# A change to a kernel

A Trainium2 kernel in raw Bass. Each change is traced through the code before it is run; then its result is given, and at the end why.

## The inputs

From the reference program:

~~~python
kernel_name = 'mk_conv_seq_d2_conv_nchw128_3ca195'
~~~

The reference program's inputs, by name, type and shape:

~~~text
x: float32 [32, 128, 56, 56]
L0_conv_dw_kernel: float32 [128, 1, 7, 7]
L0_conv_dw_bias: float32 [128]
L0_conv_ln_gamma: float32 [128]
L0_conv_ln_beta: float32 [128]
L0_conv_Wg: float32 [128, 8]
L0_conv_bg: float32 [8]
L0_conv_W1: float32 [8, 128, 512]
L0_conv_b1: float32 [8, 512]
L0_conv_W2: float32 [8, 512, 128]
L0_conv_b2: float32 [8, 128]
L0_conv_layer_scale: float32 [128, 1, 1]
L1_conv_w1: float32 [8, 128]
L1_conv_b1: float32 [8]
L1_conv_g1: float32 [8]
L1_conv_be1: float32 [8]
L1_conv_m1: float32 [8]
L1_conv_v1: float32 [8]
L1_conv_wh: float32 [128, 8]
L1_conv_bh: float32 [128]
L1_conv_ww: float32 [128, 8]
L1_conv_bw: float32 [128]
L1_conv_wc: float32 [128, 128, 3, 3]
L1_conv_bc: float32 [128]
L1_conv_g2: float32 [128]
L1_conv_be2: float32 [128]
L1_conv_m2: float32 [128]
L1_conv_v2: float32 [128]
~~~

## The kernel

This version passes the check below. Parts that the changes do not touch are left out, as marked.

~~~python
from contextlib import ExitStack
import itertools
import concourse.bass as bass
from concourse import mybir
F32 = mybir.dt.float32
BF16 = mybir.dt.bfloat16
U32 = mybir.dt.uint32
I32 = mybir.dt.int32
U16 = mybir.dt.uint16
ALU = mybir.AluOpType
ACT = mybir.ActivationFunctionType
AX_X = mybir.AxisListType.X
C = 128
# ... lines 14 to 22 left out
CHK = 7
NCHK = KT // CHK
BLOCKS = 4
LN_EPS = 1e-6
BN_EPS = 1e-5
# ... lines 28 to 33 stand in the diff
FIRST_BLOCK = 1 + CLASSES
LEAST_BLOCKS = FIRST_BLOCK + 784
ROWS = 128 * (LEAST_BLOCKS + CLASSES)
FIRST_PART = 13
def plan(n_images):
# ... lines 39 to 41 left out
    blocks = (cap + E * 127) // 128
    assert (TILES - 1) * BLOCKS < blocks <= TILES * BLOCKS and tokens == 784 * 128
    return dict(N=n_images, T=tokens, CAP=cap, PR=pairs, J=pairs * KT, LAST=blocks - (TILES - 1) * BLOCKS)
class Steps:
    def __init__(self, eng, sem, per_round):
        self.eng, self.sem, self.per_round, self.base, self.k = eng, sem, per_round, 0, 0
    def round(self, n):
        assert self.k in (0, self.per_round), (self.k, self.per_round)
        self.base, self.k = n * self.per_round, 0
    def done(self, ins):
        self.k += 1
        ins.then_inc(self.sem, 1)
        self.eng.wait_ge(self.sem, self.base + self.k)
def column(v):
    return v.rearrange("(c o) -> c o", o=1)
def row(v, partitions):
    return v.rearrange("(a c) -> a c", a=1).to_broadcast([partitions, v.shape[0]])
def set_identity(pool, ident, sem):
    pool.memset(ident, 0.0).then_inc(sem, 1)
# ... lines 61 to 63 left out
def conv_norm_phase(nc, s, x, dw_kernel, dw_bias, bands, conv, xn, ln_gamma, ln_beta, Wg, bg, logits):
    N, PR = s["N"], s["PR"]
# ... lines 66 to 69 left out
    BW = NBLK * W
# ... lines 71 to 76 left out
    XB, HB, RB, IB, SETS = 3, 3, 4, 4, 4
    LAG = 3
    XW = C + E
    CC = CHK * C
# ... lines 81 to 85 left out
    with ExitStack() as ctx:
        sb = lambda name, shape, dt=F32: ctx.enter_context(nc.sbuf_tensor(name, shape, dt))
        sem = lambda name: ctx.enter_context(nc.semaphore(name))
# ... lines 89 to 94 left out
        rows = [sb(f"rows{b}", [128, 2, BW]) for b in range(RB)]
# ... lines 96 to 117 left out
        rows_out = [sem(f"rows_out{b}") for b in range(RB)]
        pix_in = [sem(f"pix_in{b}") for b in range(IB)]
        turned, squared = sem("turned"), sem("squared")
# ... lines 121 to 130 left out
        def backwards(b):
            whole = hank[b][:]
            return bass.AP(whole.tensor, whole.offset + H - 1, [[whole.ap[0][0], TALL], [H, KS], [-1, H]])
        def half_stored(eng, hf):
            for b in range(RB):
                eng.wait_ge(rows_out[b], 32 * (NPAIR // RB) * (hf + 1))
        @block.sync
        def _(sp):
# ... lines 139 to 161 left out
            def load_pix(m):
# ... lines 163 to 166 left out
                if m >= IB:
                    sp.wait_ge(turned, (m - IB + 1) * 3)
# ... lines 169 to 209 left out
        def _(dve):
# ... lines 211 to 228 left out
            def make_hat(m):
# ... lines 230 to 240 left out
                for j in range(CHK):
                    done = dve.scalar_tensor_tensor(hat[q][:, j, :], tile(m, j)[:, 0:C], rstd[q][:, j:j + 1], gamma_r[:],
                                                    ALU.mult, ALU.mult)
                    if j % 3 == 2 or j == CHK - 1:
                        done.then_inc(hat_ready, 1)
# ... lines 246 to 251 left out
        def _(act):
# ... lines 253 to 258 left out
            def copy_out(t):
                hf, i = divmod(t, NPAIR)
                act.wait_ge(conv_done, t + 1)
                if t >= RB:
                    act.wait_ge(rows_out[t % RB], 32 * (t // RB))
# ... lines 264 to 267 left out
            def store(t):
                hf, i = divmod(t, NPAIR)
                act.wait_ge(rows_ready, t + 1)
                for blk in range(2):
                    act.dma_start(conv[hf, i * 2:i * 2 + 2, :, blk * BW:(blk + 1) * BW].rearrange("c h x -> h c x"),
                                  rows[t % RB][blk * TWO:blk * TWO + H, :, :]).then_inc(rows_out[t % RB], 16)
            def square(m):
# ... lines 275 to 279 left out
                for j in range(CHK):
                    if j % 3 == 0:
                        act.wait_ge(turned, m * 3 + j // 3 + 1)
# ... lines 283 to 303 left out
        def _(pe):
# ... lines 305 to 320 left out
            def chunk(m):
                pe.wait_ge(pix_in[m % IB], 32 * (m // IB + 1))
                strips = pix[m % IB][:].rearrange("c s h w -> c (s h w)")
                for j in range(CHK):
# ... lines 325 to 327 left out
                    if j % 3 == 2 or j == CHK - 1:
                        last.then_inc(turned, 1)
# ... lines 330 to 339 left out
            for i in range(NPAIR):
                conv_pair(NPAIR + i)
                if 0 <= i - LAG < PER_HALF:
                    if i == LAG:
                        pe.wait_ge(rows_ready, NPAIR)
                    chunk(i - LAG)
            for m in range(PER_HALF, CHUNKS):
                chunk(m)
# ... lines 348 to 360 stand in the diff
        self.chunks_scattered = sem("chunks_scattered")
    def load(self, pool, n):
        g, ch = divmod(n, NCHK)
        i = n % self.STAGED
        pool.dma_start(self.chunk[i][:].rearrange("p k c -> p (k c)"),
                       self.xn[g * 128:(g + 1) * 128, ch * CHK * C:(ch + 1) * CHK * C]).then_inc(self.chunk_in[i], 16)
    def landed(self, pool, n):
        turn, i = divmod(n, self.DOUBLED)
        pool.wait_ge(self.scattered[i], (turn + 1) * CHK * 16)
        pool.sem_inc(self.chunks_scattered, 1)
    def put(self, pool, n, limit):
        i, d = n % self.STAGED, n % self.DOUBLED
# ... lines 373 to 379 stand in the diff
        for j in range(CHK):
            at = j * self.chunks + n
            pool.indirect_dma_start(
                out=self.xy[:, :], out_offset=bass.IndirectOffsetOnAxis(ap=self.slots[:, at:at + 1], axis=0),
                in_=self.twice[d][:, j, :, :].rearrange("p h c -> p (h c)"), in_offset=None,
                bounds_check=limit, oob_is_err=False).then_inc(self.scattered[d], 16)
        if n:
            self.landed(pool, n - 1)
class Picks:
    def __init__(self, nc, ctx, s, gates):
        sb = lambda name, shape, dt=F32: ctx.enter_context(nc.sbuf_tensor(name, shape, dt))
# ... lines 391 to 396 stand in the diff
        self.w1_sb = [sb(f"w1_sb{e}", [C, NH * 128]) for e in range(E)]
        self.b1_rows, self.b2_rows, self.scale_col = sb("b1_rows", [E * NH, 128]), sb("b2_rows", [E, C]), sb("scale_col", [C, 1])
        self.b1_cols, self.b2_cols, self.beta_e = sb("b1_cols", [128, E * NH]), sb("b2_cols", [C, E]), sb("beta_e", [C, 1])
        self.ident = sb("ident_e", [128, 128])
class Tables:
    def __init__(self, nc, ctx, s):
        sb = lambda name, shape, dt: ctx.enter_context(nc.sbuf_tensor(name, shape, dt))
        self.where = sb("where", [128, POSITIONS, 2, E], U32)
        self.chunks = sb("chunks_of_tile", [128, TILES, E], U32)
def class_of(a, b):
    return a * E - a * (a - 1) // 2 + b - a
def route_phase(nc, s, logits, xy, slots, picks, tables, experts, scatter, ln_beta, W1, b1, b2, layer_scale):
    PR, J, CAP = s["PR"], s["J"], s["CAP"]
# ... lines 410 to 412 left out
    GR = PR * NCHK
    ALL = CLASSES + 1
    G0, G1 = FIRST_PART, GR - FIRST_PART
    SUM_GROUPS = [(c, min(c + 4, ALL)) for c in range(0, ALL, 4)]
    RANK_GROUPS = [(c, min(c + 5, ALL)) for c in range(0, ALL, 5)]
# ... lines 418 to 421 left out
    MARKS = GR // STEP
    EDGE = E * MARKS
    assert MARKS * STEP == GR
    with ExitStack() as ctx:
        sb = lambda name, shape, dt=F32: ctx.enter_context(nc.sbuf_tensor(name, shape, dt))
        sem = lambda name: ctx.enter_context(nc.semaphore(name))
        area = sb("area", [128, 3 * E * J])
        prio = area[:, 0:E * J].rearrange("p (e j) -> p e j", e=E)
        temp = area[:, E * J:2 * E * J]
        late = area[:, 2 * E * J:3 * E * J].bitcast(BF16)
# ... lines 432 to 437 stand in the diff
        tie = by_chunk(both[:, 0:E * J].rearrange("p (e j) -> p e j", e=E))
        kept = by_chunk(both[:, E * J:2 * E * J].rearrange("p (e j) -> p e j", e=E))
        temp_b = temp.bitcast(BF16)
        junk = temp_b[:, E * J:2 * E * J].rearrange("p (e j) -> p e j", e=E)
        ahead = by_chunk(temp_b[:, 0:E * J].rearrange("p (e j) -> p e j", e=E))
# ... lines 443 to 450 stand in the diff
            experts.w1_sb, experts.b1_rows, experts.b2_rows, experts.scale_col, experts.b1_cols, experts.b2_cols, experts.beta_e,
            experts.ident)
# ... lines 453 to 456 left out
        keep_on, early_on = sb("keep_on", [128, ALL, GR + 1], BF16), sb("early_on", [128, ALL, G0 + 1], BF16)
        junk_f = late[:, 0:E * J].bitcast(F32)
# ... lines 459 to 465 stand in the diff
        block_in, starts, one_c = (sb(n, [128, ALL]) for n in ("block_in", "starts", "one_c"))
        vacant_i = sb("vacant_i", [128, CLASSES], I32)
# ... lines 468 to 470 left out
        rows_c = sb("rows_c", [128, ALL])
        spent = both.bitcast(F32)
        fresh, done_by, shift = (spent[:, i * E * EDGE:(i + 1) * E * EDGE].rearrange("p (e i) -> p e i", e=E) for i in range(3))
        free = area[:, ALL * J // 2:]
# ... lines 475 to 498 left out
        tails_set, table_set, table_out, zeroed = map(sem, ("tails_set", "table_set", "table_out", "zeroed"))
# ... lines 500 to 505 left out
        def by_token(t):
            return t.unsqueeze(1).to_broadcast([128, E, J])
# ... lines 508 to 512 left out
        def clear_tails(eng, c0, c1):
            for a in range(c0, c1, 9):
                at = [eng.alloc_register(f"tail{next(numbers)}") for c in range(a, a + 9)]
                eng.reg_load(at, tails_u[0:1, a:a + 9])
                for r in at:
                    eng.dma_start(xy[bass.ds(eng.snap(r, donate=True, min_val=0, max_val=ROWS - 128), 128), :], zeros[:]
                                  ).then_inc(zeroed, 16)
        @block.sync
        def _(sp):
# ... lines 522 to 528 stand in the diff
            sp.dma_start(beta_e[:], column(ln_beta)).then_inc(bias_in, 16)
            sp.dma_start(scale_col[:], layer_scale.rearrange("c a b -> c (a b)")).then_inc(bias_in, 16)
            for e in range(E):
                sp.dma_start(w1_sb[e][:], W1[e]).then_inc(w1_in, 16)
            sp.wait_ge(zeroed, 48)
            sp.wait_ge(tails_set, 1)
            clear_tails(sp, 0, CLASSES // 2)
            sp.wait_ge(zeroed, 48 + 16 * CLASSES)
        @block.gpsimd
        def _(pool):
            step = Steps(pool, pool_step, 10 ** 6)
            do = step.done
            pool.memset(zeros[:], 0.0).then_inc(zeros_set, 1)
            set_identity(pool, ident[:], ident_set)
            pool.memset(ones[:], 1.0)
            for h in range(GROUPS):
                pool.memset(enough[:, h * EG:h * EG + EV], float(CAP))
                pool.memset(enough[:, h * EG + EV:(h + 1) * EG], float(2 * CAP - 128 * J))
# ... lines 547 to 551 left out
            pool.affine_select(out=below_b[:], in_=below_b[:], compare_op=ALU.is_gt, fill=0.0, base=0,
# ... lines 553 to 581 left out
            pool.wait_ge(zeroed, 48 + 16 * CLASSES)
# ... lines 583 to 586 left out
        def _(act):
            act.wait_ge(exp_ask, 1)
            act.activation(top[1], top[1], ACT.Exp).then_inc(exp_done, 1)
# ... lines 590 to 605 left out
            act.wait_ge(zeroed, 48)
# ... lines 607 to 614 left out
        def _(pe):
# ... lines 616 to 618 left out
            pe.transpose(extra[:, 0, 128:128 + E], b2_rows[:], ident[0:E, 0:E]).then_inc(bias_turned, 1)
# ... lines 620 to 652 left out
            def class_ranks(i):
                c0, c1 = RANK_GROUPS[i]
# ... lines 655 to 666 left out
        def _(dve):
            own = Steps(dve, dve_step, 10 ** 6)
            do = own.done
            def fold(out, of, op, temp, n, parts=1):
                half, quarter = (temp[:, a * n:b * n].rearrange("p (e j) -> p e j", j=n) for a, b in ((0, 4), (4, 6)))
                for i in range(parts):
                    lo, hi = 4 * i // parts, 4 * (i + 1) // parts
# ... lines 674 to 686 left out
            dve.tensor_tensor(top[1], top[1], top[0], ALU.subtract).then_inc(exp_ask, 1)
# ... lines 688 to 729 left out
            prio_k, pick0_k = by_chunk(prio), by_chunk(pick[0])
# ... lines 731 to 755 left out
            do(dve.tensor_tensor(kept, kept, taken, ALU.add))
            def bits(out, of, temp):
                do(dve.tensor_tensor(temp[:, 0:4], of[:, 0:4], of[:, 4:8], ALU.add))
                do(dve.tensor_tensor(temp[:, 4:6], temp[:, 0:2], temp[:, 2:4], ALU.add))
                do(dve.tensor_tensor(out, temp[:, 4], temp[:, 5], ALU.add))
            bits(code, kept, taken)
            codes = [2 ** a + (2 ** b if b > a else 0) for a in range(E) for b in range(a, E)] + [0]
            for c0, c1 in SUM_GROUPS:
                for c in range(c0, c1):
                    last = dve.tensor_scalar(flags[:, c], code, float(codes[c]), None, ALU.is_equal)
                last.then_inc(flags_set, 1)
            def place_classes(bank, before, c0, c1, g0, g1):
                G = g1 - g0
                ranks = bank[:, 0:(c1 - c0) * G].rearrange("p (c g) -> p c g", g=G)
                do(dve.tensor_tensor(ranks, ranks, before, ALU.add))
                for c in range(c0, c1):
                    do(dve.copy_predicated(place[:, :, g0:g1], flags[:, c, :, g0:g1].bitcast(U16),
                                           ranks[:, c - c0, :].unsqueeze(1).to_broadcast([128, CHK, G])))
                dve.sem_inc(placed, 1)
            def rank_within(g0, g1):
                for d in range(1, CHK):
                    out = inner[:, 1:, g0:g1] if d == 1 else same[:, 0:CHK - d, g0:g1]
                    do(dve.tensor_tensor(out, code[:, d:, g0:g1], code[:, 0:CHK - d, g0:g1], ALU.is_equal))
                    if d > 1:
# ... lines 780 to 785 stand in the diff
            rank_within(0, GR)
            dve.wait_ge(sums_copied, len(SUM_GROUPS))
            do(dve.tensor_scalar(blocks_c[:], rows_c[:, 0:CLASSES], 1.0 / 128, 127.0 / 128 - 0.5 + 1.0 / 256, ALU.mult, ALU.add))
# ... lines 789 to 792 left out
            dve.tensor_scalar(some[:], blocks_c[:], 0.0, None, ALU.is_gt)
            do(dve.scalar_tensor_tensor(tail_block[:], blocks_c[:], -1.0, block_at, ALU.add, ALU.add))
            do(dve.tensor_tensor(tail_block[:], tail_block[:], vacant[:], ALU.subtract))
# ... lines 796 to 798 left out
            do(dve.tensor_scalar(starts[:], block_in[:], 128.0, None, ALU.mult))
            dve.tensor_copy(run[:, :, 0], starts[:])
            dve.tensor_copy(early_run[:, :, 0], starts[:])
# ... lines 802 to 813 stand in the diff
            whole_part(marks[:, :, 1:MARKS])
            do(dve.tensor_tensor(marks[:, :, MARKS], block_at, blocks_c[:], ALU.add))
            for e in range(E):
# ... lines 817 to 822 left out
            do(dve.tensor_tensor(fresh, seen[:, :, E:], seen[:, :, 0:EDGE], ALU.subtract))
            do(dve.tensor_tensor_scan(flat(done_by), flat(edge_on[:]), flat(fresh), 0.0, ALU.mult, ALU.add))
            do(dve.tensor_tensor(shift, seen[:, :, E:], done_by, ALU.subtract))
            dve.tensor_copy(origin[:], shift[:, :, 0])
            last_i = E * EDGE - 1
            do(dve.tensor_tensor(flat(fresh)[:, 0:last_i], flat(shift)[:, 1:], flat(shift)[:, 0:last_i], ALU.subtract))
            for h in range(2):
                do(dve.tensor_scalar(rank[:, h, :], done_by[:, :, EDGE - 1], rank_base[:, h:h + 1], None, ALU.add))
            for h in range(2):
                for e in range(E):
                    at = rank[:, h, e:e + 1]
                    dve.scalar_tensor_tensor((shift, sieve)[h][:, e, :], done_by[:, e, :], at, fresh[:, e, :], ALU.is_le, ALU.mult,
                                             accum_out=moved[:, h, e:e + 1])
                    last = dve.tensor_scalar(sieve_n[:, h * E + e, :], done_by[:, e, E - 1::E], at, 0.0, ALU.is_le, ALU.add,
# ... lines 837 to 839 left out
            do(dve.tensor_tensor(address[:], address[:], origin[:].unsqueeze(1).to_broadcast([128, 2, E]), ALU.add))
# ... lines 841 to 845 left out
            do(dve.tensor_scalar(chunks_f[:], chunks_f[:], 1.0, float(GR), ALU.add, ALU.min))
            do(dve.tensor_scalar(used[:], used[:], -1.0, 1.0, ALU.mult, ALU.add))
            do(dve.tensor_tensor(used[:], used[:], dump[:].unsqueeze(1).to_broadcast([128, 2, E]), ALU.mult))
            dve.tensor_tensor(where_rows[:, :, 1, :], address[:], used[:], ALU.add).then_inc(table_set, 1)
            for i, (c0, c1) in enumerate(RANK_GROUPS):
                dve.wait_ge(class_lower, 2 + i)
                place_classes(low_bank[i % len(low_bank)], run[:, c0:c1, G0:GR], c0, c1, G0, GR)
            dve.wait_ge(placed, 1 + NRG)
            set_slots(G0, GR)
            dve.wait_ge(table_out, 64)
            dve.tensor_reduce(tables.chunks[0:1, :, :], chunks_row[0:1, :, :].rearrange("p (q j) e -> p q e j", j=BLOCKS),
                              AX_X, ALU.max)
# ... lines 858 to 864 stand in the diff
    with ExitStack() as ctx:
# ... lines 866 to 877 stand in the diff
        yt = [sb(f"yt{h}", [C, NT]) for h in range(2)]
        xt_ps = [ctx.enter_context(nc.psum_tensor(f"xt_ps{h}", [128, 512], F32)) for h in range(2)]
        hid_ps = [ctx.enter_context(nc.psum_tensor(f"hid_ps{f}", [128, 512], F32)) for f in range(NH)]
        y_ps = ctx.enter_context(nc.psum_tensor("y_ps", [128, 512], F32))
        back_ps = ctx.enter_context(nc.psum_tensor("back_ps", [128, BLOCKS, C], F32))
        w2_in = sem("w2_in")
        tile_in = [sem(f"tile_in{i}") for i in range(RING)]
        tile_out = [sem(f"tile_out{i}") for i in range(RING)]
        turned, xt_ready = sem("turned_e"), sem("xt_ready")
        hid_done, hid_ready = sem("hid_done"), sem("hid_ready")
        y_done, yt_ready = sem("y_done"), sem("yt_ready")
        back_done, out_ready = sem("back_done"), sem("out_ready")
# ... lines 890 to 901 left out
        def _(pool):
            limit = pool.to_reg(ROWS - 1)
            for n in range(EARLY, PR * NCHK):
                scatter.put(pool, n, limit)
            scatter.landed(pool, PR * NCHK - 1)
        @block.sync
        def _(sp):
# ... lines 909 to 911 left out
            def addresses(q, e, way, blocks):
                regs = [sp.alloc_register(f"row{next(numbers)}") for k in range(blocks)]
                sp.reg_load(regs, tables.where[0:1, bass.ds(q * BLOCKS, blocks), way, e])
                return [sp.snap(r, donate=True, min_val=0, max_val=2 * ROWS - 256 + 1) for r in regs]
# ... lines 916 to 922 stand in the diff
                for k in range(blocks):
                    sp.dma_start(rows_in[i][:, k, :], halves[bass.ds(at[k], 256), :].rearrange("(p h) c -> p h c", h=2)[:, 0, :]
                                 ).then_inc(tile_in[i], 16)
            def store(t, e, q, blocks):
                i = e % RING
# ... lines 928 to 934 stand in the diff
            def turn(t, e, q, first, last, before_last):
                if not (last and e + AHEAD >= E):
                    wraps = e + AHEAD >= E
                    load(t + AHEAD, (e + AHEAD) % E, q + wraps, first and not wraps,
                         LAST if last or before_last and wraps else BLOCKS)
                store(t, e, q, LAST if last else BLOCKS)
            rounds(sp, turn)
            for i in range(RING):
                sp.wait_ge(tile_out[i], 16 * (BLOCKS * (TILES - 1) + LAST))
        @block.tensor
        def _(pe):
            def rows_to_columns(t, e, q, fresh, blocks):
                pe.wait_ge(tile_in[e], q * (16 * BLOCKS) + 16 * blocks)
# ... lines 948 to 954 stand in the diff
                for f in range(NH):
                    if not fresh:
                        pe.wait_ge(hid_ready, t * NH + f - NH + 1)
# ... lines 958 to 969 left out
            def columns_to_rows(t, e, fresh, blocks):
                pe.wait_ge(yt_ready, t + 1)
                if not fresh:
                    pe.wait_ge(out_ready, t)
                for k in range(blocks):
                    last = pe.transpose(back_ps[:, k, :], yt[e % 2][:, k * 128:(k + 1) * 128], ident[:])
                last.then_inc(back_done, 1)
            rows_to_columns(0, 0, 0, True, BLOCKS)
            def turn(t, e, q, first, last, before_last):
                blocks = LAST if last else BLOCKS
# ... lines 980 to 994 left out
        def _(act):
            def turn(t, e, q, first, last, before_last):
                cols = (LAST if last else BLOCKS) * 128
                for f in range(NH):
                    if f == 0 and not (first and e < 2):
# ... lines 1000 to 1005 left out
        def _(dve):
            def columns(t, e, fresh, cols):
                dve.wait_ge(turned, t + 1)
                if not fresh:
                    dve.wait_ge(hid_done, t * NH - NH)
                dve.tensor_copy(xt[e % 2][:, 0:cols], xt_ps[e % 2][:, 0:cols]).then_inc(xt_ready, 1)
# ... lines 1012 to 1016 left out
                                  ALU.add, ALU.mult).then_inc(yt_ready, 1)
            def result(t, e, q, fresh, blocks):
# ... lines 1019 to 1040 stand in the diff
                wraps = e + 1 == E
                if not (last and wraps):
                    columns(t + 1, (e + 1) % E, first and e == 0, (LAST if last or before_last and wraps else BLOCKS) * 128)
                if not (first and e < 1):
# ... lines 1045 to 1052 stand in the diff
            result(end - 2, E - 2, TILES - 1, False, LAST)
            result(end - 1, E - 1, TILES - 1, False, LAST)
def output_phase(nc, s, x, xn, xy, ln_beta, slots, gates, logits, out, p):
    PR, N = s["PR"], s["N"]
    CC = CHK * C
# ... lines 1058 to 1068 left out
    with ExitStack() as ctx:
        sb = lambda name, shape, dt=F32: ctx.enter_context(nc.sbuf_tensor(name, shape, dt))
        sem = lambda name: ctx.enter_context(nc.semaphore(name))
        ident = sb("ident_o", [128, 128])
# ... lines 1073 to 1076 left out
        small = {n: sb("small_" + n, [RED, 1]) for n in ("b1", "g1", "be1", "m1", "v1")}
        eps, beta_c = sb("eps_o", [128, 1]), sb("beta_o", [C, 1])
        s2, shift2, tmp2 = sb("s2", [C, 1]), sb("shift2", [C, 1]), sb("tmp2", [C, 1])
# ... lines 1080 to 1088 stand in the diff
        padded = [sb(f"padded{b}", [C, 2, H + 2, PW]) for b in range(2)]
        quarter = sb("quarter", [C, 2, H, 4])
        pool_t = sb("pool_t", [C, 2, H])
# ... lines 1092 to 1122 left out
        def _(sp):
            sp.dma_start(wc_rows, p["wc"].rearrange("o c kh kw -> o (c kh kw)")).then_inc(const_in, 16)
# ... lines 1125 to 1129 left out
            def load_z(g, ch, first):
                if not first:
                    sp.wait_ge(tp_done, (g - 1) * NCHK + ch + 1)
                sp.dma_start(z[ch], xn[bass.ds(g * 128, 128), ch * CC:(ch + 1) * CC]).then_inc(xn_in[ch], 16)
            def load_x(g, b):
                sp.dma_start(summed[b][:].rearrange("c (n q) -> c n q", n=2),
                             x_v[:, bass.ds(g * 2, 2), :]).then_inc(x_in[b], 16)
# ... lines 1137 to 1150 left out
        def _(pool):
# ... lines 1152 to 1156 left out
            def set_index(n, slot):
                pool.tensor_tensor(index[slot][:], slots[:].rearrange("p (k g) -> p k g", k=CHK)[:, :, n],
                                   zero[:].to_broadcast([128, CHK]), ALU.add).then_inc(index_set, 1)
# ... lines 1160 to 1182 left out
        def _(pe):
# ... lines 1184 to 1186 left out
            for t in range(9):
                if t >= 1:
                    pe.wait_ge(const_copied, t)
                pe.transpose(cpre[:, 0:C], wc_v[:, t, :], ident[:]).then_inc(const_turned, 1)
# ... lines 1191 to 1193 left out
            pe.transpose(cpre[0:RED, 256:384], ww_rows[:], ident[:]).then_inc(const_turned, 1)
# ... lines 1195 to 1208 left out
            def body(g, b, first, last_pair, first_prev=False):
# ... lines 1210 to 1215 left out
                for ch in range(NCHK):
# ... lines 1217 to 1226 left out
                    if ch in LAST_CHUNK:
                        bank(img, i)
                        bank(img, i + 1)
                        at = g * 2 + img
                        pe.wait_ge(pooled_ready, at + 1)
                        pe.matmul(ap[0:RED, 0:A], w1_t[:], pooled[:], start=True, stop=True).then_inc(att1_done, 1)
                        bank(img, i + 2)
                        pe.wait_ge(att_ready, at + 1)
# ... lines 1235 to 1251 left out
        def _(act):
# ... lines 1253 to 1257 left out
            def conv_out(g, b, i, fresh):
# ... lines 1259 to 1266 left out
                act.dma_start(out_v[:, bass.ds(g * 2 + img, 1), hb * HB * W:(hb + 1) * HB * W],
                              outb[o][:].unsqueeze(1)).then_inc(out_done[o], 16)
            def weights(at):
                act.wait_ge(att2_done, at + 1)
# ... lines 1271 to 1295 left out
            for o in range(OUTS):
                act.wait_ge(out_done[o], 16 * (PR * NB // OUTS))
        @block.vector
        def _(dve):
# ... lines 1300 to 1312 left out
            own = Steps(dve, const_step, 10 ** 6)
            do = own.done
            do(dve.reciprocal(tmp2[:], tmp2[:]))
            do(dve.tensor_tensor(s2[:], vec["g2"][:], tmp2[:], ALU.mult))
            do(dve.tensor_tensor(shift2[:], vec["bc"][:], vec["m2"][:], ALU.subtract))
            do(dve.scalar_tensor_tensor(shift2[:], shift2[:], s2[:, 0:1], vec["be2"][:], ALU.mult, ALU.add))
            do(dve.reciprocal(tmp1[:], tmp1[:]))
            do(dve.tensor_tensor(s1[:], small["g1"][:], tmp1[:], ALU.mult))
            do(dve.tensor_tensor(shift1[:], small["b1"][:], small["m1"][:], ALU.subtract))
            dve.scalar_tensor_tensor(shift1[:], shift1[:], s1[:, 0:1], small["be1"][:], ALU.mult, ALU.add).then_inc(const_ready, 1)
            dve.wait_ge(const_ready, 1)
            dve.wait_ge(margins_set, 1)
            steps = Steps(dve, dve_step, 7)
            def sums(g, ch):
# ... lines 1327 to 1337 stand in the diff
            def add(g, b, ch):
                n, q = g * NCHK + ch, (b + ch) % 2
                dve.wait_ge(tp_done, n + 1)
                if ch == 0:
                    dve.wait_ge(x_in[b], (g - b) * 8 + 16)
                part = summed[b][:, ch * CC:(ch + 1) * CC].rearrange("c (t k) -> c k t", k=CHK)
                dve.scalar_tensor_tensor(part, tp[q][:, 0:CC].rearrange("c (k t) -> c k t", k=CHK), beta_c[:, 0:1], part,
                                         ALU.add, ALU.add).then_inc(added, 1)
            def attend(g, b, img, last):
                at = g * 2 + img
                image = summed[b][:, img * HW:(img + 1) * HW]
                steps.round(at)
                dve.tensor_reduce(quarter[:, 0].rearrange("c h q -> c (h q)"),
                                  image.rearrange("c (a r) -> c a r", r=W // 4), AX_X, ALU.add)
                steps.done(dve.tensor_reduce(quarter[:, 1], image.rearrange("c (q r w) -> c w q r", q=4, w=W), AX_X, ALU.add))
                full, halfw, quart = 1.0 / W, 2.0 / W, 4.0 / W
                steps.done(dve.tensor_tensor(pool_t[:], quarter[:, :, :, 2], quarter[:, :, :, 3], ALU.add))
                steps.done(dve.tensor_scalar(pool_t[:], pool_t[:], full, None, ALU.mult))
                steps.done(dve.scalar_tensor_tensor(pool_t[:], quarter[:, :, :, 1], full + halfw, pool_t[:], ALU.mult, ALU.add))
                dve.scalar_tensor_tensor(pooled[:].rearrange("c (d h) -> c d h", d=2), quarter[:, :, :, 0],
                                         full + halfw + quart, pool_t[:], ALU.mult, ALU.add).then_inc(pooled_ready, 1)
                dve.wait_ge(att1_done, at + 1)
                steps.done(dve.tensor_scalar(att[0][:], ap[0:RED, 0:A], s1[:, 0:1], shift1[:, 0:1], ALU.mult, ALU.add))
                steps.done(dve.tensor_scalar(att[1][:], att[0][:], 3.0, 0.0, ALU.add, ALU.max))
                steps.done(dve.tensor_scalar(att[1][:], att[1][:], 6.0, 1.0 / 6.0, ALU.min, ALU.mult))
# ... lines 1363 to 1365 left out
                dve.wait_ge(weigh_ready, at + 1)
                inner = padded[b][:, img, 1:1 + H, 1:1 + W]
                a_h = weigh[:, 0:H].unsqueeze(2).to_broadcast([C, H, W])
                a_w = weigh[:, H:A].unsqueeze(1).to_broadcast([C, H, W])
                dve.tensor_tensor(inner, image.rearrange("c (h w) -> c h w", h=H), a_w, ALU.mult).then_inc(half_scaled, 1)
                dve.wait_ge(half_scaled, at + 1)
                dve.tensor_tensor(inner, inner, a_h, ALU.mult).then_inc(scaled, 1)
            def body(g, b, first, last_pair):
                for ch in range(NCHK):
                    if first and ch == 0 or (ch - 1) % NCHK not in LAST_CHUNK:
# ... lines 1376 to 1381 left out
def build(nc, x, dw_kernel, dw_bias, ln_gamma, ln_beta, Wg, bg, W1, b1, W2, b2, layer_scale,
          w1, ab1, g1, be1, m1, v1, wh, bh, ww, bw, wc, bc, g2, be2, m2, v2, out):
# ... lines 1384 to 1390 stand in the diff
        conv_norm_phase(nc, s, x, dw_kernel, dw_bias, bands, conv, xn, ln_gamma, ln_beta, Wg, bg, logits)
        slots = ctx.enter_context(nc.sbuf_tensor("slots", [128, s["J"]], U32))
# ... lines 1393 to 1399 stand in the diff
                      g2=g2, be2=be2, m2=m2, v2=v2)
        output_phase(nc, s, x, xn, xy, ln_beta, slots, gates, logits, out, params)
_INS = ["x"] + ["L0_conv_" + n for n in ("dw_kernel", "dw_bias", "ln_gamma", "ln_beta", "Wg", "bg", "W1", "b1", "W2", "b2", "layer_scale")] \
    + ["L1_conv_" + n for n in ("w1", "b1", "g1", "be1", "m1", "v1", "wh", "bh", "ww", "bw", "wc", "bc", "g2", "be2", "m2", "v2")]
def kernel(**inputs):
# ... lines 1405 to 1410 left out
    for name in _INS:
        a = _np.ascontiguousarray(inputs[name])
        arrays[f"in_{name}_dram"] = a
        args.append(nc.dram_tensor(f"in_{name}_dram", a.shape, _mybir.dt.from_np(a.dtype), kind="ExternalInput").ap())
    shape = inputs["x"].shape
    args.append(nc.dram_tensor("out_dram", shape, _mybir.dt.float32, kind="ExternalOutput").ap())
# ... lines 1417 to 1419 left out
~~~

## The check

Each version is built for the chip and then run in the instruction-level simulator with its race detector on. The run must end, and the outputs must be finite and agree with the reference within bounds. A version can fail by a data race, a semaphore race, a deadlock, NaN or inf, wrong values, a read of memory that it has not written, or a refusal by the build. The simulator fills memory that was never written with NaN and refuses most reads of bytes that still belong to an earlier tile.

## Change 1, to the kernel above

~~~diff
--- before.py
+++ after.py
@@ -28,6 +28,8 @@
 SEARCH_STEPS = 24
 EARLY = 6
 CLASSES = E * (E + 1) // 2
+HALF = C + 1
+FAR_KEY = 512.0
 TILES = 33
 POSITIONS = TILES * BLOCKS
 POSITIONS_USED = 130
@@ -348,13 +350,14 @@
 class Scatter:
     STAGED = 2
     DOUBLED = 2
-    def __init__(self, nc, ctx, s, xn, xy, slots):
+    def __init__(self, nc, ctx, s, xn, xy, slots, gates, masks):
         sb = lambda name, shape, dt=F32: ctx.enter_context(nc.sbuf_tensor(name, shape, dt))
         sem = lambda name: ctx.enter_context(nc.semaphore(name))
         self.xn, self.xy, self.slots = xn, xy, slots
+        self.gates, self.masks = (t[:].rearrange("p h (k g) -> p k h g", k=CHK) for t in (gates, masks))
         self.chunks = s["PR"] * NCHK
         self.chunk = [sb(f"chunk{i}", [128, CHK, C]) for i in range(self.STAGED)]
-        self.twice = [sb(f"twice{i}", [128, CHK, 2, C]) for i in range(self.DOUBLED)]
+        self.twice = [sb(f"twice{i}", [128, CHK, 2, HALF]) for i in range(self.DOUBLED)]
         self.chunk_in = [sem(f"chunk_in{i}") for i in range(self.STAGED)]
         self.copied = sem("copied")
         self.scattered = [sem(f"scattered{i}") for i in range(self.DOUBLED)]
@@ -373,7 +376,11 @@
         pool.wait_ge(self.chunk_in[i], (n // self.STAGED + 1) * 16)
         if n >= self.DOUBLED:
             pool.wait_ge(self.scattered[d], (n // self.DOUBLED) * CHK * 16)
-        pool.tensor_copy(self.twice[d][:], self.chunk[i][:].unsqueeze(2).to_broadcast([128, CHK, 2, C])).then_inc(self.copied, 1)
+        pool.tensor_copy(self.twice[d][:, :, :, C], self.gates[:, :, :, n])
+        for h in range(2):
+            last = pool.tensor_tensor(self.twice[d][:, :, h, 0:C], self.chunk[i][:],
+                                      self.masks[:, :, h, n].unsqueeze(2).to_broadcast([128, CHK, C]), ALU.mult)
+        last.then_inc(self.copied, 1)
         pool.wait_ge(self.copied, n + 1)
         if n + self.STAGED < self.chunks:
             self.load(pool, n + self.STAGED)
@@ -391,6 +398,7 @@
         J = s["J"]
         self.top = [gates[:, c, :] for c in range(2)]
         self.code, self.code0 = (sb(n, [128, J], BF16) for n in ("code", "code0"))
+        self.masks = sb("masks", [128, 2, J], BF16)
 class Experts:
     def __init__(self, nc, ctx):
         sb = lambda name, shape, dt=F32: ctx.enter_context(nc.sbuf_tensor(name, shape, dt))
@@ -432,6 +440,7 @@
         pick = [late[:, c * E * J:(c + 1) * E * J].rearrange("p (e j) -> p e j", e=E) for c in (1, 0)]
         whole = area[:].bitcast(BF16)
         assert ALL * J <= 5 * E * J
+        ahead_free = whole[:, ALL * J:ALL * J + 3 * J]
         flags = whole[:, 0:ALL * J].rearrange("p (c k g) -> p c k g", c=ALL, k=CHK)
         both = logits[:].rearrange("p e j -> p (e j)").bitcast(BF16)
         by_chunk = lambda t: t.rearrange("p e (k g) -> p e k g", k=CHK)
@@ -443,8 +452,11 @@
         taken = by_chunk(temp_b[:, E * J:2 * E * J].rearrange("p (e j) -> p e j", e=E))
         top = picks.top
         code, code0 = (t[:].rearrange("p (k g) -> p k g", k=CHK) for t in (picks.code, picks.code0))
+        top_k, masks_k = ([t.rearrange("p (k g) -> p k g", k=CHK) for t in u] for u in (picks.top, [picks.masks[:, h, :] for h in range(2)]))
         slots_k = slots[:].rearrange("p (k g) -> p k g", k=CHK)
         first, rel = (sb(n, [128, J]) for n in ("first", "rel"))
+        code1, key0, key1 = (ahead_free[:, i * J:(i + 1) * J].rearrange("p (k g) -> p k g", k=CHK) for i in range(3))
+        weight0 = both[:, 6 * J:8 * J].bitcast(F32).rearrange("p (k g) -> p k g", k=CHK)
         place = first[:].rearrange("p (k g) -> p k g", k=CHK)
         same, inner = (rel[:].bitcast(BF16)[:, i * J:(i + 1) * J].rearrange("p (k g) -> p k g", k=CHK) for i in range(2))
         w1_sb, b1_rows, b2_rows, scale_col, b1_cols, b2_cols, beta_e, ident = (
@@ -459,7 +471,7 @@
         tie_run = junk_f[:, 0:E * (GR + 1)].rearrange("p (e g) -> p e g", e=E)
         tie_from = junk_f[:, E * (GR + 1):E * (2 * GR + 1)].rearrange("p (e g) -> p e g", e=E)
         run, early_run = sb("run", [128, ALL, GR + 1]), sb("early_run", [128, ALL, G0 + 1])
-        zeros = sb("zeros", [128, 2 * C])
+        zeros = sb("zeros", [128, 2 * HALF])
         rows_i = sb("rows_i", [128, 1], I32)
         blocks_c, tail_block, some, vacant = (
             sb(n, [128, CLASSES]) for n in ("blocks_c", "tail_block", "some", "vacant"))
@@ -522,7 +534,7 @@
             sp.wait_ge(zeros_set, 1)
             for r0, r1 in ((0, FIRST_BLOCK), (LEAST_BLOCKS, ROWS // 128)):
                 sp.dma_start(xy[r0 * 128:r1 * 128, :].rearrange("(a p) c -> p a c", p=128),
-                             zeros[:].unsqueeze(1).to_broadcast([128, r1 - r0, 2 * C])).then_inc(zeroed, 16)
+                             zeros[:].unsqueeze(1).to_broadcast([128, r1 - r0, 2 * HALF])).then_inc(zeroed, 16)
             sp.dma_start(xy[ROWS:ROWS + 1, :], zeros[0:1, :]).then_inc(zeroed, 16)
             sp.dma_start(b1_rows[:], b1.rearrange("e (q f) -> (e q) f", q=NH)).then_inc(bias_in, 16)
             sp.dma_start(b2_rows[:], b2).then_inc(bias_in, 16)
@@ -780,6 +792,25 @@
                         do(dve.tensor_tensor(inner[:, d:, g0:g1], inner[:, d:, g0:g1], same[:, 0:CHK - d, g0:g1], ALU.add))
             def set_slots(g0, g1):
                 do(dve.tensor_tensor(slots_k[:, :, g0:g1], place[:, :, g0:g1], inner[:, :, g0:g1], ALU.add))
+            def find_gates(g0, g1):
+                ones_of, all_of = tie[:, :, :, g0:g1], kept[:, :, :, g0:g1]
+                do(dve.tensor_tensor(ones_of, pick0_k[:, :, :, g0:g1], all_of, ALU.mult))
+                bits(code0[:, :, g0:g1], ones_of, ones_of)
+                c0, c1, k0, k1, w0 = code0[:, :, g0:g1], code1[:, :, g0:g1], key0[:, :, g0:g1], key1[:, :, g0:g1], weight0[:, :, g0:g1]
+                lo, hi = (top_k[h][:, :, g0:g1] for h in range(2))
+                do(dve.tensor_tensor(c1, code[:, :, g0:g1], c0, ALU.subtract))
+                dve.tensor_scalar(k0, c0, 0.0, FAR_KEY, ALU.is_equal, ALU.mult)
+                do(dve.tensor_scalar(k1, c1, 0.0, FAR_KEY, ALU.is_equal, ALU.mult))
+                dve.tensor_tensor(k0, k0, c0, ALU.add)
+                do(dve.tensor_tensor(k1, k1, c1, ALU.add))
+                dve.tensor_tensor(k0, k1, k0, ALU.is_lt)
+                do(dve.scalar_tensor_tensor(w0, c0, 0.0, lo, ALU.is_gt, ALU.mult))
+                dve.tensor_copy(lo, w0)
+                do(dve.scalar_tensor_tensor(hi, c1, 0.0, hi, ALU.is_gt, ALU.mult))
+                do(dve.copy_predicated(lo, k0.bitcast(U16), hi))
+                do(dve.copy_predicated(hi, k0.bitcast(U16), w0))
+                for h in range(2):
+                    do(dve.tensor_scalar(masks_k[h][:, :, g0:g1], top_k[h][:, :, g0:g1], 0.0, None, ALU.is_gt))
             def whole_part(t):
                 do(dve.tensor_scalar(t, t, MAGIC, None, ALU.add))
                 do(dve.tensor_scalar(t, t, MAGIC, None, ALU.subtract))
@@ -802,12 +833,12 @@
             do(dve.tensor_copy(early_run[:, :, 1:], run[:, :, 1:G0 + 1]))
             do(dve.tensor_tensor_scan(flat(early_run[:]), flat(early_on[:]), flat(early_run[:]), 0.0, ALU.mult, ALU.add))
             dve.wait_ge(class_lower, 1)
+            find_gates(0, G0)
             place_classes(early_bank, early_run[:, :, 0:G0], 0, ALL, 0, G0)
             dve.wait_ge(placed, 1)
             set_slots(0, G0)
             dve.sem_inc(early_set, 1)
-            do(dve.tensor_tensor(tie, pick0_k, kept, ALU.mult))
-            bits(code0, tie, tie)
+            find_gates(G0, GR)
             do(dve.tensor_tensor_scan(flat(run[:]), flat(keep_on[:]), flat(run[:]), 0.0, ALU.mult, ALU.add))
             dve.tensor_copy(marks[:, :, 0], block_at)
             do(dve.tensor_scalar(marks[:, :, 1:MARKS], run[:, 0:CLASSES, STEP:GR:STEP], 1.0 / 128, -0.5 + 1.0 / 256, ALU.mult, ALU.add))
@@ -858,7 +889,6 @@
 def expert_phase(nc, s, xy, picks, gates, tables, experts, scatter, W2):
     PR, J, LAST = s["PR"], s["J"], s["LAST"]
     NT = BLOCKS * 128
-    FAR_KEY = 512.0
     RING = E
     AHEAD = 5
     chunks_scattered = scatter.chunks_scattered
@@ -866,12 +896,9 @@
         sb = lambda name, shape, dt=F32: ctx.enter_context(nc.sbuf_tensor(name, shape, dt))
         sem = lambda name: ctx.enter_context(nc.semaphore(name))
         halves = xy.rearrange("r (h c) -> (r h) c", h=2)
-        code1, key0, key1, swap = (sb(n, [128, J], BF16) for n in ("code1", "key0", "key1", "swap"))
-        weight0 = sb("weight0", [128, J])
-        gate_step = sem("gate_step")
         w1_sb, b1_cols, b2_cols, scale_col, ident = experts.w1_sb, experts.b1_cols, experts.b2_cols, experts.scale_col, experts.ident
         w2_sb = [sb(f"w2_sb{e}", [128, NH, C]) for e in range(E)]
-        rows_in = [sb(f"rows_in{i}", [128, BLOCKS, C]) for i in range(RING)]
+        rows_in = [sb(f"rows_in{i}", [128, BLOCKS, HALF]) for i in range(RING)]
         rows_out = [sb(f"rows_out{i}", [128, BLOCKS, C]) for i in range(RING)]
         xt = [sb(f"xt{h}", [C, NT]) for h in range(2)]
         hid = [sb(f"hid{h}", [128, NH, NT]) for h in range(2)]
@@ -916,7 +943,7 @@
             def load(t, e, q, fresh, blocks):
                 i = e % RING
                 if not fresh:
-                    sp.wait_ge(turned, t - RING + 1)
+                    sp.wait_ge(out_ready, t - RING + 1)
                 at = addresses(q, e, 0, blocks)
                 sp.wait_ge(chunks_scattered, sp.value_load(tables.chunks[0:1, bass.ds(q, 1), e:e + 1].rearrange("p q e -> p (q e)"),
                                                            min_val=1, max_val=PR * NCHK))
@@ -928,7 +955,7 @@
                 sp.wait_ge(out_ready, t + 1)
                 at = addresses(q, e, 1, blocks)
                 for k in range(blocks):
-                    sp.dma_start(halves[bass.ds(at[k], 256), :].rearrange("(p h) c -> p h c", h=2)[:, 0, :], rows_out[i][:, k, :]
+                    sp.dma_start(halves[bass.ds(at[k], 256), :].rearrange("(p h) c -> p h c", h=2)[:, 0, 0:C], rows_out[i][:, k, :]
                                  ).then_inc(tile_out[i], 16)
             for e in range(AHEAD):
                 load(e, e, 0, True, BLOCKS)
@@ -948,7 +975,7 @@
                 if not fresh:
                     pe.wait_ge(xt_ready, t - 1)
                 for k in range(blocks):
-                    last = pe.transpose(xt_ps[e % 2][:, k * 128:(k + 1) * 128], rows_in[e][:, k, :], ident[:])
+                    last = pe.transpose(xt_ps[e % 2][:, k * 128:(k + 1) * 128], rows_in[e][:, k, 0:C], ident[:])
                 last.then_inc(turned, 1)
             def up(t, e, fresh, cols):
                 pe.wait_ge(xt_ready, t + 1)
@@ -1019,22 +1046,9 @@
                 dve.wait_ge(back_done, t + 1)
                 if not fresh:
                     dve.wait_ge(tile_out[e], q * (16 * BLOCKS))
-                dve.tensor_copy(rows_out[e][:, 0:blocks, :], back_ps[:, 0:blocks, :]).then_inc(out_ready, 1)
-            def split_gates():
-                own = Steps(dve, gate_step, 10 ** 6)
-                do = own.done
-                code, code0 = picks.code, picks.code0
-                do(dve.tensor_tensor(code1[:], code[:], code0[:], ALU.subtract))
-                dve.tensor_scalar(key0[:], code0[:], 0.0, FAR_KEY, ALU.is_equal, ALU.mult)
-                do(dve.tensor_scalar(key1[:], code1[:], 0.0, FAR_KEY, ALU.is_equal, ALU.mult))
-                dve.tensor_tensor(key0[:], key0[:], code0[:], ALU.add)
-                do(dve.tensor_tensor(key1[:], key1[:], code1[:], ALU.add))
-                dve.tensor_tensor(swap[:], key1[:], key0[:], ALU.is_lt)
-                do(dve.scalar_tensor_tensor(weight0[:], code0[:], 0.0, gates[:, 0, :], ALU.is_gt, ALU.mult))
-                dve.tensor_copy(gates[:, 0, :], weight0[:])
-                do(dve.scalar_tensor_tensor(gates[:, 1, :], code1[:], 0.0, gates[:, 1, :], ALU.is_gt, ALU.mult))
-                do(dve.copy_predicated(gates[:, 0, :], swap[:].bitcast(U16), gates[:, 1, :]))
-                do(dve.copy_predicated(gates[:, 1, :], swap[:].bitcast(U16), weight0[:]))
+                for k in range(blocks):
+                    last = dve.tensor_scalar(rows_out[e][:, k, :], back_ps[:, k, :], rows_in[e][:, k, C:HALF], None, ALU.mult)
+                last.then_inc(out_ready, 1)
             columns(0, 0, True, NT)
             def turn(t, e, q, first, last, before_last):
                 blocks = LAST if last else BLOCKS
@@ -1045,8 +1059,6 @@
                     scale(t - 1, (e - 1) % E, first and e <= 2, (blocks if e >= 1 else BLOCKS) * 128)
                 if not (first and e < 2):
                     result(t - 2, (e - 2) % E, q - (1 if e < 2 else 0), first, blocks if e >= 2 else BLOCKS)
-                if first and e == 4:
-                    split_gates()
             rounds(dve, turn)
             end = TILES * E
             scale(end - 1, E - 1, False, LAST * 128)
@@ -1080,9 +1092,10 @@
         s1, shift1, tmp1 = sb("s1", [RED, 1]), sb("shift1", [RED, 1]), sb("tmp1", [RED, 1])
         zero = sb("zero_o", [128, 1], U32)
         index = [sb(f"index_o{c}", [128, CHK], U32) for c in range(NCHK)]
-        y_ring = sb("y_ring", [128, NCHK * 2 * CC])
-        y = [y_ring[:, c * 2 * CC:(c + 1) * 2 * CC].rearrange("p (k h c) -> p k h c", k=CHK, h=2) for c in range(NCHK)]
-        wc_rows = y_ring[:, (NCHK - 1) * 2 * CC:(NCHK - 1) * 2 * CC + C * 9]
+        y_ring = sb("y_ring", [128, NCHK * 2 * CHK * HALF])
+        YC = 2 * CHK * HALF
+        y = [y_ring[:, c * YC:(c + 1) * YC].rearrange("p (k h c) -> p k h c", k=CHK, h=2) for c in range(NCHK)]
+        wc_rows = y_ring[:, (NCHK - 1) * YC:(NCHK - 1) * YC + C * 9]
         z_ring = logits[:].rearrange("p e j -> p (e j)")
         z = [z_ring[:, c * CC:(c + 1) * CC] for c in range(NCHK)]
         summed = [sb(f"summed{b}", [C, 2 * HW]) for b in range(2)]
@@ -1327,11 +1340,9 @@
                 n = g * NCHK + ch
                 dve.wait_ge(y_in[ch], g * (CHK * 16) + CHK * 16)
                 dve.wait_ge(xn_in[ch], g * 16 + 16)
+                rows = z[ch].rearrange("p (k c) -> p k c", k=CHK)
                 for c in range(2):
-                    for j in range(CHK):
-                        part = z[ch][:, j * C:(j + 1) * C]
-                        last = dve.scalar_tensor_tensor(part, y[ch][:, j, c, :],
-                                                        gates[:, c, bass.ds(j * (PR * NCHK) + n, 1)], part, ALU.mult, ALU.add)
+                    last = dve.tensor_tensor(rows, rows, y[ch][:, :, c, 0:C], ALU.add)
                     last.then_inc((first_added, z_ready)[c], 1)
                     if c == 0:
                         dve.wait_ge(first_added, n + 1)
@@ -1384,7 +1395,7 @@
     s = plan(x.shape[0])
     bands = nc.dram_tensor("bands", (C * KS, 2 * H), F32).ap()
     conv = nc.dram_tensor("conv", (2, C, H, s["N"] // 2 * W), F32).ap()
-    xy = nc.dram_tensor("xy", (ROWS + 1, 2 * C), F32).ap()
+    xy = nc.dram_tensor("xy", (ROWS + 1, 2 * HALF), F32).ap()
     xn = nc.dram_tensor("xn", (s["PR"] * 128, KT * C), F32).ap()
     with ExitStack() as ctx:
         logits = ctx.enter_context(nc.sbuf_tensor("logits", [128, E, s["J"]], F32))
@@ -1393,7 +1404,7 @@
         gates = ctx.enter_context(nc.sbuf_tensor("gates", [128, 2, s["J"]], F32))
         with ExitStack() as own:
             picks, tables, experts = Picks(nc, own, s, gates), Tables(nc, own, s), Experts(nc, own)
-            scatter = Scatter(nc, own, s, xn, xy, slots)
+            scatter = Scatter(nc, own, s, xn, xy, slots, gates, picks.masks)
             route_phase(nc, s, logits, xy, slots, picks, tables, experts, scatter, ln_beta, W1, b1, b2, layer_scale)
             expert_phase(nc, s, xy, picks, gates, tables, experts, scatter, W2)
         params = dict(w1=w1, b1=ab1, g1=g1, be1=be1, m1=m1, v1=v1, wh=wh, bh=bh, ww=ww, bw=bw, wc=wc, bc=bc,
~~~

### Trace

**Step 1. Hunks in order.**
- Globals: `HALF = C + 1` and `FAR_KEY` are added.
- `Scatter`: takes `gates` and `masks`; `twice` becomes `[128, CHK, 2, HALF]`. `put` copies gates into column C and multiplies the chunk by the masks.
- `Picks`: adds `masks`, `[128, 2, J]` BF16.
- Route views: `ahead_free`, `code1`, `key0`, `key1`, `weight0`, `top_k`, `masks_k`. `zeros` is widened, and so are the zeroing DMAs.
- Route DVE: `find_gates(0, G0)` before the early placement, `find_gates(G0, GR)` in place of the old `tie`/`bits` pair.
- Expert phase: the split tensors and `gate_step` are removed; `rows_in` is 129 wide; `load` waits on `out_ready`; stores and transposes take `0:C`; `result` scales by column C; `split_gates` is removed.
- Output: `y_ring` has stride YC; `sums` adds without gates. `build`: `xy` is `2 * HALF` wide.

**Step 2. Sizes.** `bits` uses 4+4 entries, so E=8, CLASSES=36 and ALL=37. `tokens == 784 * 128` gives J=784. The output views split two images into NCHK chunks of 896, and `z` must fit in `logits` (8·784 = 7·896), so NCHK=7 and GR=112. G0=13.

**Step 3. Does the scratch overlap live data?** In BF16 elements, `area` holds 48J. `flags` is 0..37J and `ahead_free` is 37J..40J. `late` starts at 32J, and `pick[0]` is its second half, 40J..48J. The three keys therefore touch neither flags nor `pick[0]`. `tie_run` and `tie_from` take 8·113+8·112 = 1800 words, 3600 BF16 elements from 32J, ending below 37J. `free` begins at 37J too. Its visible users come after `find_gates(G0, GR)`, where the old code still needed `pick[0]`; the lines that carve `free` are left out, so a pool or ACT write into 37J..40J cannot be excluded.

**Step 4. `weight0`.** `both[:, 6 * J:8 * J]` is `tie` entries 6 and 7. `bits(code0, ones_of, ones_of)` reads entries 4:8 in its first instruction and waits; the last sum reads 4 and 5. Entries 6 and 7 are then dead. In the first call `weight0` is written at bytes not matching tie columns 0:13, but the second call rewrites `tie[..., 13:112]` from `pick0_k` and `kept`. `kept` starts at 8J and survives. `bits(code, kept, taken)` used `taken` as temp, leaving `kept` whole.

**Step 5. DVE order inside `find_gates`.** The `k0` scalar op has no wait, but the following `do` on k1 waits for a later instruction in the same in-order queue. The same holds for `k0+c0`, for the `is_lt`, and for `tensor_copy(lo, w0)` before `do(... hi ...)`. `w0` reads `lo` and finishes before `lo` is overwritten. The two predicated copies each wait. Every mask write is in a `do`.

**Step 6. Values.** Take pick0=5, pick1=2, both kept: c0=32, c1=4, k0=32, k1=4, swap true; lo gets hi's weight and hi gets w0. Half 0 belongs to the lower expert, matching the codes `a < b`. Only pick1 kept: k0=512, swap, hi=0. Only pick0: k1=512, no swap, hi=0. None: both 0. Codes up to 192 and 512 are exact in BF16. Are `top[0]` and `top[1]` final weights by then? The exp is asked for at line 687, long before; the finishing lines are left out.

**Step 7. Pool operands.** `self.gates[:, :, :, n]` is `[128, 7, 2]`, as is `twice[d][:, :, :, C]`. Each masked product is `[128, 7, 128]`, all in SBUF. The three instructions write disjoint bytes; each Q7 core finishes its share before the next instruction, and `last` increments `copied` before the DMAs. A reused `twice` is still guarded by `scattered[d]`, e.g. n=2 waits 112.

**Step 8. Who writes gates and masks before `put`?** Early puts need n=0..5, inside 0:13; `early_set` follows both `find_gates(0, G0)` and `set_slots(0, G0)`. `find_gates(G0, GR)` writes columns 13..111 per k while pool reads 0..5: disjoint bytes, the same interleaving as `set_slots(G0, GR)` against slots. Later puts, n=6 and up, are in the expert phase. The `early_set` wait on the pool is in a left-out line.

**Step 9. DRAM rows.** A scattered row is 258 floats, and `twice[d][:, j]` is 2·129. `halves` rearranges 258 to h=2, c=129. The largest start 2·ROWS−255 plus 256 rows ends at 2·ROWS+1, within 2·ROWS+2. `zeros` is 258 wide, so tail and edge rows have gate 0. Loads take 129 into `HALF`; stores write `0:C` only, leaving the gate.

**Step 10. `rows_in` lifetime.** It is now read by DVE in `result`. At e=3 of the first round, `load(8)` reuses slot 0 and waits `out_ready >= 1`, met by result(0). A middle load t=100 waits 93, so result(92) is done. `store(t-1)` already waited for t, and the load needs only t−2, so no cycle arises. result(t) follows `back_done`, which follows the transposes and hence `tile_in`; the gate column has landed. The last results use slots 6 and 7, whose later loads are suppressed.

**Step 11. `result` operands.** `tensor_scalar` reads one PSUM tensor and a `[128, 1]` SBUF pointer. `back_ps` is protected by `out_ready`, incremented once per tile through `last`.

**Step 12. Output without gates.** A used half contains gate·y. An unused half formerly held x and was cancelled by gate 0; now the mask makes it zero before the scatter, and no expert writes it. A dropped token has zeros in both. `first_added` and `z_ready` still rise once per chunk. `y` is 7·2·129 per chunk, and `wc_rows` takes 1152 of YC=1806. The gather lines are left out; a gather written on `y[ch][:, j]` would follow the new width.

**Step 13. Space.** The route phase grows by 3136 (masks), 112 (`twice`) and 8 bytes; the expert phase shrinks; the output grows by 392. Several allocations are left out, so a full route sum cannot be formed; the printed large ones come to roughly 200 KB of about 212,800 bytes under an assumed NH of 4, so a refusal is possible but not shown.

**Step 14. Weighing.** No fault follows from the printed lines. The remaining doubts are the route-phase space and the hidden users of 37J..40J. The riskiest new access is DVE's late read of `rows_in[e][:, k, C:HALF]`, closed by `sp.wait_ge(out_ready, t - RING + 1)`. The forecast is a pass.

Verdict before the run: it passes the check (chance of passing: 80 in 100).

### Result

The version passed the check. It also gave the right result on a Trainium2 chip.

## Why change 1 passed

A near version produced NaN or inf:

~~~text
NonfiniteError: area has 112 nan elements, 0.015782828282828284%
~~~

From that version to this one:

~~~diff
--- before.py
+++ after.py
@@ -441,5 +441,5 @@
         whole = area[:].bitcast(BF16)
         assert ALL * J <= 5 * E * J
-        ahead_free = whole[:, ALL * J:ALL * J + 6 * J]
+        ahead_free = whole[:, ALL * J:ALL * J + 3 * J]
         flags = whole[:, 0:ALL * J].rearrange("p (c k g) -> p c k g", c=ALL, k=CHK)
         both = logits[:].rearrange("p e j -> p (e j)").bitcast(BF16)
@@ -457,5 +457,5 @@
         first, rel = (sb(n, [128, J]) for n in ("first", "rel"))
         code1, key0, key1 = (ahead_free[:, i * J:(i + 1) * J].rearrange("p (k g) -> p k g", k=CHK) for i in range(3))
-        weight0 = ahead_free[:, 4 * J:6 * J].bitcast(F32).rearrange("p (k g) -> p k g", k=CHK)
+        weight0 = both[:, 6 * J:8 * J].bitcast(F32).rearrange("p (k g) -> p k g", k=CHK)
         place = first[:].rearrange("p (k g) -> p k g", k=CHK)
         same, inner = (rel[:].bitcast(BF16)[:, i * J:(i + 1) * J].rearrange("p (k g) -> p k g", k=CHK) for i in range(2))
~~~

The delicate point is where `find_gates` keeps scratch while it runs twice. The second call, `find_gates(G0, GR)`, still reads `pick0_k` in columns 13..111, so the first call must leave `pick[0]` intact. In BF16 elements of `area`, `flags` is 0..37J and `pick[0]` is 40J..48J. `ahead_free` is now 37J..40J and holds only `code1`, `key0` and `key1`. `weight0` sits in `both[:, 6 * J:8 * J]`, entries 6 and 7 of `tie`, which are dead once the first addition in `bits` has read them. The second call rewrites its columns of `tie` before reading them.

The near version put `weight0` at `ahead_free[:, 4 * J:6 * J]`, 41J..43J, which is entries 1 and 2 of `pick[0]`. The first call wrote fp32 weights there and the second read their 16-bit halves as BF16. For example, weights of columns 7..12 at k=0 fill BF16 positions 14..25. That some halves decode as NaN is likely the source of the 112.

The message fits that read. 112 at 0.0157828% means 709,632 elements, or 128·5544, and 5544 = 8·7·99: exactly the `area` operand `pick0_k[:, :, :, g0:g1]` for 13..112. The rule, that scratch must not overlap data still to be read, comes from the code. The message names only `area`.

The trace in hindsight. Steps 3 and 4 decided it. Step 3 put the keys at 37J..40J, clear of `pick[0]` at 40J..48J. Step 4 showed entries 6 and 7 of `tie` dead before `weight0` is written. Step 14 ranked the `rows_in` read as riskiest, while the near run broke at the scratch placement.



Left-out lines carried part of steps 3 (users of `free`), 6 (final weights), 8 (the `early_set` wait), 12 (the gathers) and 13 (space, with a guessed NH). The simulator pass and the right result on the chip settle these doubts for this version: it fits, and no hidden user harmed the result.

To carry over. When a computation is split into two calls over column ranges, place its scratch against every operand the second call still reads. Count offsets in one element size, since an fp32 view packed over BF16 data reaches columns outside the range it is indexed by.
